# LayerNormed residual block: two routed low-rank FFNs around a median-pruned gated FFN

A Trainium2 kernel in raw Bass, and a series of changes to it. Each change is traced through the code, then its result is given.

The rows of `x` are processed in tiles of 128, and each tile, loaded and normalized beforehand, passes through three consecutive steps of `emit`: the first routed low-rank FFN with the gate and up products, then seven rounds of median search on the gate magnitudes, then the down product and the second routed FFN. All engines run the same step sequence, four steps unrolled, a hardware loop of two steps per trip, and an unrolled tail. Weights and activations are split into fp16 high and low parts, so each chunk of a product is three PE matmuls accumulated in one of eight PSUM banks. Scalar makes the high parts, activations and sign counts, Vector makes the low parts, routing, search and residual sums, Pool makes the inverse standard deviations and Sync moves data. Crossings between engines are ordered by named semaphores, most of which count up over the tiles, and Vector's own dependent instructions are ordered mostly by `dve_chain`.

## The inputs

The reference program's inputs, by name, type and shape:

~~~text
L0_attn_x: float32 [8, 256, 512]
L0_attn_w_gate: float32 [1376, 512]
L0_attn_w_up: float32 [1376, 512]
L0_attn_w_down: float32 [512, 1376]
L0_ffn_A: float32 [64, 16, 512]
L0_ffn_B: float32 [64, 512, 16]
L0_ffn_Wr: float32 [64, 512]
~~~

## The kernel

This version passes the check below.

~~~python
from contextlib import ExitStack
import concourse.bass as bass
from concourse import mybir
ALU = mybir.AluOpType
ACT = mybir.ActivationFunctionType
AX = mybir.AxisListType
F32 = mybir.dt.float32
F16 = mybir.dt.float16
BF16 = mybir.dt.bfloat16
I32 = mybir.dt.int32
P = 128
BANK = 512
EPS = 1e-5
TOPK = 16
NEG = -3.0e38
ROUNDS = 7
DAMP = (1.0, 0.9, 0.6, 0.5, 0.4, 0.4)
GUESS = 5.7715e-4
SPACING = 8.95e-7
class Matrix:
    def __init__(self, name, chunks, width, per_piece, last_rows, stage, at, bank):
        self.name, self.chunks, self.width = name, chunks, width
        self.pieces = []
        c = 0
        while c < chunks:
            if last_rows < P and c == chunks - 1:
                self.pieces.append((c, 1, last_rows))
                c += 1
                continue
            n = min(per_piece, (chunks - 1 if last_rows < P else chunks) - c)
            self.pieces.append((c, n, P))
            c += n
        self.stage, self.at, self.bank = stage, at, bank
class Chain:
    def __init__(self, engine, sem):
        self.engine, self.sem, self.base, self.count = engine, sem, 0, 0
    def __call__(self, instruction, wait=None):
        instruction.then_inc(self.sem, 1)
        self.count += 1
        if wait is None:
            self.engine.wait_ge(self.sem, self.base + self.count)
        else:
            wait(self.engine, self.sem, self.base + self.count)
def build(nc, x, w_r, w_a, w_b, w_g, w_u, w_d, out):
    N, D = x.shape
    KE, KR, I = w_r.shape[1], w_a.shape[1], w_g.shape[1]
    RANK = KR // KE
    NT = N // P
    DC, RC, IC = D // P, KR // P, -(-I // P)
    IPAD = IC * P
    LAST = I - (IC - 1) * P
    ZEROED = I // 2
    assert 2 * ZEROED == I and D == BANK and KR == 2 * BANK
    SQRT_D_BITS = 10
    XS = float(2 ** SQRT_D_BITS)
    GATE_S = 2.0 ** -15
    VAL_S = 2.0 ** -45
    LOOP_FROM, LOOP_TO = 4, NT - 2
    assert (LOOP_TO - LOOP_FROM) % 2 == 0
    MR = Matrix("r", DC, KE, DC, P, 0, 4 * KR, 7)
    MA = Matrix("a", DC, KR, 1, P, 0, 0, 5)
    MB = Matrix("b", RC, D, 2, P, 1, 0, 1)
    MG = Matrix("g", DC, I, 1, P, 0, 0, 2)
    MU = Matrix("u", DC, I, 1, P, 1, 0, 5)
    MD = Matrix("d", IC, D, 2, LAST, 0, 0, 1)
    MATS = [MR, MA, MB, MG, MU, MD]
    dram = {"r": w_r, "a": w_a, "b": w_b, "g": w_g, "u": w_u, "d": w_d}
    with ExitStack() as ctx:
        def sb(name, shape, dt):
            return ctx.enter_context(nc.sbuf_tensor(name, shape, dt))
        def sem(name):
            return ctx.enter_context(nc.semaphore(name))
        ps = ctx.enter_context(nc.psum_tensor("ps", [P, 8 * BANK], F32))
        def bank(b, n=BANK, lo=0):
            return ps[:, b * BANK + lo:b * BANK + lo + n]
        hi = {m.name: sb(f"w_{m.name}_hi", [P, m.chunks, m.width], F16) for m in MATS}
        lo = {m.name: sb(f"w_{m.name}_lo", [P, m.chunks, m.width], F16) for m in MATS}
        stages = [sb("stage0", [P, IC * BANK], F32), sb("stage1", [P, IC * BANK], F32)]
        val = [stages[1][:, IPAD * b:IPAD * (b + 1)] for b in range(2)]
        cand = stages[1][:, 2 * IPAD:2 * IPAD + I]
        mag = [sb(f"mag{b}", [P, I], F32) for b in range(2)]
        gate = sb("gate", [P, I], F32)
        keep = sb("keep", [P, I], F16)
        signs = sb("signs", [P, I], BF16)
        squares = [signs[:, :], keep[:, :].bitcast(BF16)]
        xin = [sb(f"xin{b}", [P, D], F32) for b in range(2)]
        x1 = [sb(f"x1_{b}", [P, D], F32) for b in range(2)]
        x2 = sb("x2", [P, D], F32)
        y = [sb(f"y{b}", [P, D], F32) for b in range(2)]
        normed = {j: sb(f"normed{j}", [P, D], F32) for j in (1, 2, 3)}
        xt_hi = {j: sb(f"xt_hi{j}", [P, DC, P], F16) for j in (1, 2, 3)}
        xt_lo = {j: sb(f"xt_lo{j}", [P, DC, P], F16) for j in (1, 2, 3)}
        routed = sb("routed", [P, KR], F32)
        pt_hi = sb("pt_hi", [P, RC, P], F16)
        pt_lo = sb("pt_lo", [P, RC, P], F16)
        vt_hi = sb("vt_hi", [P, IC, P], F16)
        vt_lo = sb("vt_lo", [P, IC, P], F16)
        ident = sb("ident", [P, P], F32)
        ones = sb("ones", [P, P], BF16)
        scores = sb("scores", [P, KE], F32)
        work1 = sb("work1", [P, KE], F32)
        work2 = sb("work2", [P, KE], F32)
        expd = sb("expd", [P, KE], F32)
        chosen = sb("chosen", [P, KE], F32)
        weight = sb("weight", [P, KE], F32)
        flags = sb("flags", [P, 32], F32)
        flags_t = sb("flags_t", [P, 32], F32)
        small = sb("small", [P, 64], F32)
        ints = sb("ints", [P, 16], I32)
        stats = {j: sb(f"stats{j}", [P, 6], F32) for j in (1, 2, 3)}
        mv = {j: sb(f"mv{j}", [P, 2], F32) for j in (1, 2, 3)}
        cols = {}
        def col(name, n=1, t=small):
            if name not in cols:
                cols[name] = cols.get("#", 0)
                cols["#"] = cols[name] + n
                assert cols["#"] <= 64
            return t[:, cols[name]:cols[name] + n]
        top_a, top_b, cand8, evens = (col(n, 8) for n in ("top_a", "top_b", "cand8", "evens"))
        neg_max, total, inv_total = col("neg_max"), col("total"), col("inv_total")
        mag_sum, step, thr, bal, off, far, move = (
            col(n) for n in ("mag_sum", "step", "thr", "bal", "off", "far", "move"))
        kth, above = col("kth"), col("above")
        unscale_r, unscale_f, unscale_g, unscale_m = (
            col(n) for n in ("unscale_r", "unscale_f", "unscale_g", "unscale_m"))
        scale = {m.name: col("scale_" + m.name) for m in MATS}
        half_exp = {m.name: col("half_exp_" + m.name) for m in MATS}
        norm2 = col("norm2")
        exp_sum = col("exp_sum")
        rvar = {j: sb(f"rvar{j}", [P, 2], F32) for j in (1, 2, 3)}
        neg_half = sb("neg_half", [P, 1], F32)
        flagged = ints[:, 8:9]
        x_loaded = [sem(f"x_loaded{b}") for b in range(2)]
        stored = [sem(f"stored{b}") for b in range(2)]
        w_loaded = {m.name: [sem(f"w_{m.name}_loaded{n}") for n in range(len(m.pieces))]
                    for m in MATS}
        const_made = sem("const_made")
        squared, norm_summed, scale_made = sem("squared"), sem("norm_summed"), sem("scale_made")
        w_hi_made, w_lo_made = sem("w_hi_made"), sem("w_lo_made")
        var_ready = {j: sem(f"var_ready{j}") for j in (1, 2, 3)}
        rstd_half = sem("rstd_half")
        rstd_ready = {j: sem(f"rstd_ready{j}") for j in (1, 2, 3)}
        normed_ready = {j: sem(f"normed_ready{j}") for j in (1, 2, 3)}
        xt_turned = {j: sem(f"xt_turned{j}") for j in (1, 2, 3)}
        xt_hi_ready = {j: sem(f"xt_hi_ready{j}") for j in (1, 2, 3)}
        xt_lo_ready = {j: sem(f"xt_lo_ready{j}") for j in (1, 2, 3)}
        scores_done = {j: sem(f"scores_done{j}") for j in (1, 3)}
        experts_done = {j: sem(f"experts_done{j}") for j in (1, 3)}
        max_ready = {j: sem(f"max_ready{j}") for j in (1, 3)}
        exp_ready = {j: sem(f"exp_ready{j}") for j in (1, 3)}
        routed_ready = {j: sem(f"routed_ready{j}") for j in (1, 3)}
        pt_turned = {j: sem(f"pt_turned{j}") for j in (1, 3)}
        pt_hi_ready = {j: sem(f"pt_hi_ready{j}") for j in (1, 3)}
        pt_lo_ready = {j: sem(f"pt_lo_ready{j}") for j in (1, 3)}
        ffn1_done, down_done, ffn3_done = sem("ffn1_done"), sem("down_done"), sem("ffn3_done")
        x1_ready, out_read = sem("x1_ready"), sem("out_read")
        gate_done, up_done = sem("gate_done"), sem("up_done")
        tanh_ready, gate_ready, mag_ready = sem("tanh_ready"), sem("gate_ready"), sem("mag_ready")
        thr_ready, counted = sem("thr_ready"), sem("counted")
        val_ready, kept_ready = sem("val_ready"), sem("kept_ready")
        vt_turned, vt_hi_ready, vt_lo_ready = (
            sem("vt_turned"), sem("vt_hi_ready"), sem("vt_lo_ready"))
        dve_chain = sem("dve_chain")
        def pieces_before(m):
            return sum(len(k.pieces) for k in MATS[:MATS.index(m)])
        def stage(m, c, n, rows):
            a = stages[m.stage][0:rows, m.at + c * m.width:m.at + (c + n) * m.width]
            return a.rearrange("p (c w) -> p c w", c=n)
        def nth(t, parity):
            return 8 * (t - parity) + 16
        def wait_apart(engine, semaphore, value):
            if not isinstance(value, int):
                value = engine.to_reg(value)
                engine.wait_ge(const_made, 4)
            engine.wait_ge(semaphore, value)
        def loop_steps(engine, emit, chain=None, per_step=0):
            for i in range(LOOP_FROM):
                emit(i, i % 2, i)
            if chain is not None:
                chain.base, before, chain.count = chain.count, chain.count, 0
            with engine.Fori(LOOP_FROM, LOOP_TO, 2) as i:
                if chain is not None:
                    chain.base = i * per_step + (before - LOOP_FROM * per_step)
                emit(i, 0, LOOP_FROM)
                emit(i + 1, 1, LOOP_FROM)
                if chain is not None:
                    assert chain.count == 2 * per_step, chain.count
            if chain is not None:
                chain.base, chain.count = before + (LOOP_TO - LOOP_FROM) * per_step, 0
            for i in range(LOOP_TO, NT + 2):
                emit(i, i % 2, i)
        def parts(like):
            return like < NT, like + 1 < NT, 1 <= like <= NT, like >= 2
        block = ctx.enter_context(nc.Block())
        @block.sync
        def _(sp):
            def load_x(i, b, like):
                if like >= 2:
                    sp.wait_ge(x1_ready, i - 1)
                sp.dma_start(xin[b][:, :], x[bass.ds(i * P, P), :]).then_inc(x_loaded[b], 16)
            def load_w(m, after=None):
                if after is not None:
                    sp.wait_ge(w_hi_made, pieces_before(after) + len(after.pieces))
                    sp.wait_ge(w_lo_made, pieces_before(after) + len(after.pieces))
                for n, (c, k, rows) in enumerate(m.pieces):
                    src = dram[m.name][c * P:c * P + (k - 1) * P + rows, :]
                    sp.dma_start(stage(m, c, k, rows), src.rearrange("(c p) w -> p c w", c=k)
                                 ).then_inc(w_loaded[m.name][n], 16)
            def emit(i, b, like):
                cur, nxt, med, mid = parts(like)
                if like == 0:
                    load_w(MG, MA)
                    load_w(MU, MB)
                    load_w(MD, MG)
                if nxt and like >= 1:
                    load_x(i + 1, 1 - b, like + 1)
                if mid:
                    sp.wait_ge(out_read, 2 * i)
                    sp.dma_start(out[bass.ds((i - 2) * P, P), :], y[b][:, :]).then_inc(stored[b], 16)
            load_x(0, 0, 0)
            load_w(MR)
            load_w(MA)
            load_x(1, 1, 1)
            load_w(MB)
            loop_steps(sp, emit)
            for b in range(2):
                sp.wait_ge(stored[b], nth(NT - 2 + b, b))
        @block.gpsimd
        def _(pool):
            pool.memset(ones[:, :], 1.0).then_inc(const_made, 1)
            pool.memset(neg_half[:, :], -0.5).then_inc(const_made, 1)
            pool.memset(ident[:, :], 0.0).then_inc(const_made, 1)
            pool.wait_ge(const_made, 3)
            pool.affine_select(out=ident[:, :], in_=ident[:, :], compare_op=ALU.not_equal, fill=1.0,
                               base=0, pattern=[[-1, P]], channel_multiplier=1
                               ).then_inc(const_made, 1)
            def rstd(j, t, turn):
                wait_apart(pool, var_ready[j], t + 1)
                pool.tensor_scalar(rvar[j][:, 0:1], mv[j][:, 1:2], EPS, XS ** -2, ALU.add, ALU.mult
                                   ).then_inc(rstd_half, 1)
                pool.wait_ge(rstd_half, turn)
                pool.tensor_tensor(rvar[j][:, 1:2], rvar[j][:, 0:1], neg_half[:, :], ALU.pow
                                   ).then_inc(rstd_ready[j], 1)
            def emit(i, b, like):
                cur, nxt, med, mid = parts(like)
                if like < 2:
                    before = 1 + 2 * i
                elif like < NT:
                    before = 3 * i - 1
                else:
                    before = 2 * NT - 2 + i
                n = 0
                if mid:
                    n += 1
                    rstd(3, i - 2, before + n)
                if cur:
                    n += 1
                    rstd(2, i, before + n)
                if nxt:
                    n += 1
                    rstd(1, i + 1, before + n)
            rstd(1, 0, 1)
            loop_steps(pool, emit)
        @block.tensor
        def _(pe):
            def three(dst, m, k, cols, x_hi, x_lo, start, stop):
                w_hi, w_lo = hi[m.name][:, k, cols], lo[m.name][:, k, cols]
                pe.matmul(dst, x_hi, w_hi, start=start, stop=False)
                pe.matmul(dst, x_lo, w_hi, start=False, stop=False)
                return pe.matmul(dst, x_hi, w_lo, start=False, stop=stop)
            def norms(m):
                for n, (c, k, rows) in enumerate(m.pieces):
                    turn = pieces_before(m) + n
                    pe.wait_ge(squared, turn + 1)
                    sq = squares[turn % 2]
                    for q in range(k):
                        for o in range(0, m.width, BANK):
                            w = min(BANK, m.width - o)
                            mm = pe.matmul(bank(m.bank + o // BANK, w), ones[0:rows, :],
                                           sq[0:rows, q * m.width + o:q * m.width + o + w],
                                           start=c + q == 0, stop=c + q == m.chunks - 1)
                    mm.then_inc(norm_summed, 1)
            def split_done(m):
                pe.wait_ge(w_hi_made, pieces_before(m) + len(m.pieces))
                pe.wait_ge(w_lo_made, pieces_before(m) + len(m.pieces))
            def turn_x(j, t):
                pe.wait_ge(normed_ready[j], t + 1)
                for c in range(DC):
                    mm = pe.transpose(bank(0, P, c * P), normed[j][:, c * P:(c + 1) * P],
                                      ident[:, :])
                mm.then_inc(xt_turned[j], 1)
            def turn_p(j, t, first):
                pe.wait_ge(routed_ready[j], t + 1)
                for c in range(RC):
                    mm = pe.transpose(bank(first + c // 4, P, (c % 4) * P),
                                      routed[:, c * P:(c + 1) * P], ident[:, :])
                    if c % 4 == 3:
                        mm.then_inc(pt_turned[j], 1)
            def turn_v(i, b, like):
                pe.wait_ge(kept_ready, i - 1)
                if like <= NT:
                    pe.wait_ge(gate_ready, i)
                for c in range(IC):
                    mm = pe.transpose(bank(2 + c // 4, P, (c % 4) * P),
                                      val[b][:, c * P:(c + 1) * P], ident[:, :])
                    if c % 4 == 3 or c == IC - 1:
                        mm.then_inc(vt_turned, 1)
            def wait_xt(j, t):
                pe.wait_ge(xt_hi_ready[j], t + 1)
                pe.wait_ge(xt_lo_ready[j], t + 1)
            def experts(j, hook=None):
                for k in range(DC):
                    mm = three(bank(7, KE), MR, k, slice(0, KE), xt_hi[j][:, k, :],
                               xt_lo[j][:, k, :], k == 0, k == DC - 1)
                mm.then_inc(scores_done[j], 1)
                for o in range(2):
                    for k in range(DC):
                        if hook is not None and o == 1 and k == 2:
                            hook()
                        mm = three(bank(5 + o), MA, k, slice(o * BANK, (o + 1) * BANK),
                                   xt_hi[j][:, k, :], xt_lo[j][:, k, :], k == 0, k == DC - 1)
                mm.then_inc(experts_done[j], 1)
            def combine(j, t, dst, done, hook=None):
                for c in range(RC):
                    if c % 4 == 0:
                        pe.wait_ge(pt_hi_ready[j], 2 * t + c // 4 + 1)
                        pe.wait_ge(pt_lo_ready[j], 2 * t + c // 4 + 1)
                    if hook is not None and c == 6:
                        hook()
                    mm = three(dst, MB, c, slice(0, D), pt_hi[:, c, :], pt_lo[:, c, :],
                               c == 0, c == RC - 1)
                mm.then_inc(done, 1)
            def wide(m, first, hook=None):
                for o in range(0, I, BANK):
                    w = min(BANK, I - o)
                    if hook is not None and o == 2 * BANK:
                        hook()
                    for k in range(DC):
                        mm = three(bank(first + o // BANK, w), m, k, slice(o, o + w),
                                   xt_hi[2][:, k, :], xt_lo[2][:, k, :], k == 0, k == DC - 1)
                return mm
            def down(i, hook):
                for c in range(IC):
                    if c % 4 == 0:
                        pe.wait_ge(vt_hi_ready, 3 * (i - 2) + c // 4 + 1)
                        pe.wait_ge(vt_lo_ready, 3 * (i - 2) + c // 4 + 1)
                    if c == 0:
                        pe.wait_ge(out_read, 2 * i - 2)
                    if c == 8:
                        hook()
                    mm = three(bank(1), MD, c, slice(0, D), vt_hi[:, c, :], vt_lo[:, c, :],
                               c == 0, c == IC - 1)
                mm.then_inc(down_done, 1)
            def emit(i, b, like):
                cur, nxt, med, mid = parts(like)
                if mid:
                    turn_v(i, b, like)
                if cur:
                    wait_xt(1, i)
                    if like >= 1:
                        pe.wait_ge(val_ready, i)
                    experts(1)
                if mid:
                    down(i, (lambda: turn_p(1, i, 5)) if cur else (lambda: None))
                elif cur:
                    turn_p(1, i, 5)
                if like == 0:
                    norms(MB)
                    split_done(MB)
                if cur:
                    if like >= 1:
                        pe.wait_ge(gate_ready, i)
                    combine(1, i, bank(4), ffn1_done,
                            (lambda: turn_x(3, i - 2)) if mid else None)
                elif mid:
                    turn_x(3, i - 2)
                if mid:
                    wait_xt(3, i - 2)
                    experts(3, (lambda: turn_x(2, i)) if cur else None)
                elif cur:
                    turn_x(2, i)
                if like == 0:
                    norms(MG)
                    split_done(MG)
                if cur:
                    wait_xt(2, i)
                    wide(MG, 2).then_inc(gate_done, 1)
                    if like == 0:
                        norms(MU)
                        split_done(MU)
                    if mid:
                        pe.wait_ge(routed_ready[3], i - 1)
                    def turn_last():
                        pe.wait_ge(gate_ready, i + 1)
                        turn_p(3, i - 2, 2)
                    wide(MU, 5, turn_last if mid else None).then_inc(up_done, 1)
                elif mid:
                    turn_p(3, i - 2, 2)
                if nxt:
                    turn_x(1, i + 1)
                if like == 0:
                    norms(MD)
                    split_done(MD)
                if mid:
                    pe.wait_ge(out_read, 2 * i - 1)
                    combine(3, i - 2, bank(1), ffn3_done)
            pe.wait_ge(const_made, 4)
            norms(MR)
            norms(MA)
            turn_x(1, 0)
            split_done(MR)
            split_done(MA)
            loop_steps(pe, emit)
        @block.scalar
        def _(act):
            def square(m):
                for n, (c, k, rows) in enumerate(m.pieces):
                    turn = pieces_before(m) + n
                    act.wait_ge(w_loaded[m.name][n], 16)
                    if turn >= 2:
                        act.wait_ge(norm_summed, turn - 1)
                    act.activation(
                        squares[turn % 2][0:rows, 0:k * m.width].rearrange("p (c w) -> p c w", c=k),
                        stage(m, c, k, rows), ACT.Square).then_inc(squared, 1)
            def split_hi(m):
                act.wait_ge(scale_made, MATS.index(m) + 1)
                for c, k, rows in m.pieces:
                    act.activation(hi[m.name][0:rows, c:c + k, :], stage(m, c, k, rows), ACT.Copy,
                                   scale=scale[m.name][0:rows, :]).then_inc(w_hi_made, 1)
            def xt_to_hi(j, t):
                act.wait_ge(xt_turned[j], t + 1)
                act.activation(xt_hi[j][:, :, :], bank(0).rearrange("p (c t) -> p c t", c=DC),
                               ACT.Copy).then_inc(xt_hi_ready[j], 1)
            def pt_to_hi(j, t, first):
                for h in range(2):
                    act.wait_ge(pt_turned[j], 2 * t + h + 1)
                    act.activation(pt_hi[:, 4 * h:4 * h + 4, :],
                                   bank(first + h).rearrange("p (c t) -> p c t", c=4),
                                   ACT.Copy).then_inc(pt_hi_ready[j], 1)
            def count(i, b, n):
                act.wait_ge(thr_ready, ROUNDS * (i - 1) + n + 1)
                act.activation(signs[:, :], mag[1 - b][:, :], ACT.Sign, bias=thr, scale=-1.0,
                               accum_out=bal).then_inc(counted, 1)
            def exps(j, t):
                act.wait_ge(max_ready[j], t + 1)
                act.activation(expd[:, :], scores[:, :], ACT.Exp, bias=neg_max, scale=unscale_r
                               ).then_inc(exp_ready[j], 1)
            def emit(i, b, like):
                cur, nxt, med, mid = parts(like)
                def median(n):
                    if med:
                        count(i, b, n)
                if mid:
                    for h in range(3):
                        w = min(4, IC - 4 * h)
                        act.wait_ge(vt_turned, 3 * (i - 2) + h + 1)
                        act.activation(vt_hi[:, 4 * h:4 * h + w, :],
                                       bank(2 + h, w * P).rearrange("p (c t) -> p c t", c=w),
                                       ACT.Copy).then_inc(vt_hi_ready, 1)
                median(0)
                if cur:
                    exps(1, i)
                median(1)
                if like == 0:
                    square(MB)
                    split_hi(MB)
                if cur:
                    pt_to_hi(1, i, 5)
                median(2)
                median(3)
                if mid:
                    xt_to_hi(3, i - 2)
                if like == 0:
                    square(MG)
                if cur:
                    xt_to_hi(2, i)
                if like == 0:
                    split_hi(MG)
                median(4)
                if mid:
                    exps(3, i - 2)
                median(5)
                median(6)
                if like == 0:
                    square(MU)
                if cur:
                    act.wait_ge(gate_done, i + 1)
                    if like >= 1:
                        act.wait_ge(val_ready, i)
                    act.activation(gate[:, :], bank(2, I), ACT.Tanh, scale=unscale_g
                                   ).then_inc(tanh_ready, 1)
                if like == 0:
                    split_hi(MU)
                if cur:
                    act.wait_ge(gate_ready, i + 1)
                    act.activation(mag[b][:, :], gate[:, :], ACT.Abs, accum_out=mag_sum
                                   ).then_inc(mag_ready, 1)
                if mid:
                    pt_to_hi(3, i - 2, 2)
                if nxt:
                    xt_to_hi(1, i + 1)
                if like == 0:
                    square(MD)
                    split_hi(MD)
            square(MR)
            square(MA)
            split_hi(MR)
            split_hi(MA)
            xt_to_hi(1, 0)
            loop_steps(act, emit)
        @block.vector
        def _(dve):
            link = Chain(dve, dve_chain)
            def make_scale(m):
                dve.wait_ge(norm_summed, pieces_before(m) + len(m.pieces))
                read = dve.tensor_reduce(norm2, bank(m.bank, m.width), AX.X, ALU.max)
                if m.bank == 1:
                    read.then_inc(out_read, 1)
                    dve.wait_ge(out_read, 1 if m is MB else 2)
                else:
                    link(read)
                link(dve.tensor_scalar(ints[:, 0:1], norm2.bitcast(I32), 23, None,
                                       ALU.logical_shift_right))
                link(dve.tensor_scalar(ints[:, 1:2], ints[:, 0:1], 1, None, ALU.add))
                link(dve.tensor_scalar(ints[:, 2:3], ints[:, 1:2], 1, None,
                                       ALU.logical_shift_right))
                link(dve.tensor_scalar(half_exp[m.name], ints[:, 2:3], 1.0, None, ALU.mult))
                link(dve.tensor_scalar(ints[:, 3:4], ints[:, 2:3], -1.0, 205.0, ALU.mult, ALU.add))
                dve.tensor_scalar(scale[m.name].bitcast(I32), ints[:, 3:4], 23, None,
                                  ALU.logical_shift_left).then_inc(scale_made, 1)
                dve.wait_ge(scale_made, MATS.index(m) + 1)
            def make_unscale(dst, names, plus):
                total_exp = half_exp[names[0]]
                for n in names[1:]:
                    link(dve.tensor_tensor(exp_sum, total_exp, half_exp[n], ALU.add))
                    total_exp = exp_sum
                link(dve.tensor_scalar(ints[:, 4:5], total_exp, float(plus), 0.0, ALU.add, ALU.max))
                link(dve.tensor_scalar(dst.bitcast(I32), ints[:, 4:5], 23, None,
                                       ALU.logical_shift_left))
            def split_lo(m):
                for n, (c, k, rows) in enumerate(m.pieces):
                    dve.wait_ge(w_hi_made, pieces_before(m) + n + 1)
                    dve.scalar_tensor_tensor(
                        out=lo[m.name][0:rows, c:c + k, :], in0=stage(m, c, k, rows),
                        scalar=scale[m.name][0:rows, :], in1=hi[m.name][0:rows, c:c + k, :],
                        op0=ALU.mult, op1=ALU.subtract).then_inc(w_lo_made, 1)
                dve.wait_ge(w_lo_made, pieces_before(m) + len(m.pieces))
            def norm_stats(j, src):
                link(dve.bn_stats(stats[j][:, :], src), wait_apart)
                dve.bn_aggr(mv[j][:, :], stats[j][:, :]).then_inc(var_ready[j], 1)
            def norm_apply(j, t, src):
                dve.wait_ge(rstd_ready[j], t + 1)
                dve.tensor_scalar(normed[j][:, :], src, mv[j][:, 0:1], rvar[j][:, 1:2],
                                  ALU.subtract, ALU.mult).then_inc(normed_ready[j], 1)
            def xt_to_lo(j, t):
                dve.wait_ge(xt_hi_ready[j], t + 1)
                dve.tensor_tensor(xt_lo[j][:, :, :], bank(0).rearrange("p (c t) -> p c t", c=DC),
                                  xt_hi[j][:, :, :], ALU.subtract).then_inc(xt_lo_ready[j], 1)
            def pt_to_lo(j, t, first):
                for h in range(2):
                    dve.wait_ge(pt_hi_ready[j], 2 * t + h + 1)
                    dve.tensor_tensor(pt_lo[:, 4 * h:4 * h + 4, :],
                                      bank(first + h).rearrange("p (c t) -> p c t", c=4),
                                      pt_hi[:, 4 * h:4 * h + 4, :],
                                      ALU.subtract).then_inc(pt_lo_ready[j], 1)
            def choose(j, t):
                dve.wait_ge(scores_done[j], t + 1)
                link(dve.tensor_copy(scores[:, :], bank(7, KE)), wait_apart)
                link(dve.max(top_a, scores[:, :]))
                dve.tensor_scalar(neg_max, top_a[:, 0:1], unscale_r, -1.0, ALU.mult, ALU.mult
                                  ).then_inc(max_ready[j], 1)
                link(dve.match_replace(out=work1[:, :], in_to_replace=top_a,
                                       in_values=scores[:, :], imm_value=NEG), wait_apart)
                link(dve.max(top_b, work1[:, :]), wait_apart)
                link(dve.match_replace(out=work2[:, :], in_to_replace=top_b,
                                       in_values=work1[:, :], imm_value=NEG))
            def route(j, t):
                dve.wait_ge(exp_ready[j], t + 1)
                link(dve.scalar_tensor_tensor(out=chosen[:, :], in0=work2[:, :], scalar=NEG / 2,
                                              in1=expd[:, :], op0=ALU.is_lt, op1=ALU.mult,
                                              accum_out=total))
                link(dve.reciprocal(inv_total, total))
                link(dve.tensor_scalar(weight[:, :], chosen[:, :], inv_total, GATE_S,
                                       ALU.mult, ALU.mult))
                dve.wait_ge(experts_done[j], t + 1)
                dve.tensor_tensor(
                    routed[:, :].rearrange("p (k r) -> p k r", r=RANK),
                    ps[:, 5 * BANK:5 * BANK + KR].rearrange("p (k r) -> p k r", r=RANK),
                    weight[:, :].unsqueeze(2).to_broadcast([P, KE, RANK]),
                    ALU.mult).then_inc(routed_ready[j], 1)
            def search(i, n):
                dve.wait_ge(counted, ROUNDS * (i - 1) + n + 1)
                link(dve.tensor_scalar(off, bal, -7.0, None, ALU.add))
                link(dve.tensor_scalar(far, off, off, 7.5 ** 2, ALU.mult, ALU.is_gt))
                link(dve.scalar_tensor_tensor(out=move, in0=off, scalar=far, in1=step,
                                              op0=ALU.mult, op1=ALU.mult))
                dve.scalar_tensor_tensor(out=thr, in0=move, scalar=DAMP[n], in1=thr,
                                         op0=ALU.mult, op1=ALU.add).then_inc(thr_ready, 1)
            def bisect(m):
                found, bit, trial, grown = (ints[:, c:c + 1] for c in (9, 10, 11, 12))
                dve.memset(found, 0)
                dve.memset(bit, 1 << 30)
                dve.drain()
                with dve.Fori(0, 31):
                    dve.tensor_tensor(trial, found, bit, ALU.bitwise_or)
                    dve.drain()
                    dve.tensor_scalar(keep[:, :], m, trial.bitcast(F32), None, ALU.is_lt, ALU.add,
                                      accum_out=above)
                    dve.drain()
                    dve.tensor_scalar(far, above, float(ZEROED) - 0.5, None, ALU.is_lt)
                    dve.drain()
                    dve.scalar_tensor_tensor(out=grown, in0=bit, scalar=far, in1=bit,
                                             op0=ALU.mult, op1=ALU.min)
                    dve.drain()
                    dve.tensor_tensor(found, found, grown, ALU.bitwise_or)
                    dve.tensor_scalar(bit, bit, 1, None, ALU.logical_shift_right)
                    dve.drain()
                exact = found.bitcast(F32)
                run = [cand.bitcast(F16)[:, h * I:(h + 1) * I] for h in range(2)]
                dve.tensor_scalar(keep[:, :], m, exact, None, ALU.is_lt, ALU.add, accum_out=above)
                dve.tensor_scalar(run[0], m, exact, None, ALU.is_equal)
                dve.drain()
                dve.tensor_scalar(off, above, -1.0, float(ZEROED), ALU.mult, ALU.add)
                s, src = 1, 0
                while s < I:
                    dve.tensor_tensor(run[1 - src][:, s:I], run[src][:, s:I], run[src][:, 0:I - s],
                                      ALU.add)
                    dve.tensor_copy(run[1 - src][:, 0:s], run[src][:, 0:s])
                    dve.drain()
                    s, src = 2 * s, 1 - src
                dve.tensor_scalar(run[1 - src], m, exact, None, ALU.is_equal)
                dve.drain()
                dve.scalar_tensor_tensor(out=run[src], in0=run[src], scalar=off, in1=run[1 - src],
                                         op0=ALU.is_gt, op1=ALU.mult)
                dve.drain()
                dve.scalar_tensor_tensor(out=keep[:, :], in0=m, scalar=exact, in1=run[src],
                                         op0=ALU.is_gt, op1=ALU.add)
                dve.drain()
            def select(i, b):
                m = mag[1 - b][:, :]
                dve.wait_ge(counted, ROUNDS * i)
                link(dve.scalar_tensor_tensor(out=cand, in0=m, scalar=thr, in1=m,
                                              op0=ALU.is_lt, op1=ALU.mult), wait_apart)
                link(dve.max(cand8, cand))
                link(dve.scalar_tensor_tensor(out=top_a, in0=evens, scalar=bal, in1=cand8,
                                              op0=ALU.is_equal, op1=ALU.mult, accum_out=kth))
                link(dve.tensor_scalar(keep[:, :], m, kth, None, ALU.is_gt, ALU.add,
                                       accum_out=above))
                link(dve.tensor_scalar(flags[:, 0:1], above, float(I - ZEROED), None,
                                       ALU.not_equal))
                link(dve.transpose(flags_t[:, :], flags[:, :]))
                link(dve.tensor_reduce(flagged, flags_t[:, :], AX.X, ALU.max), wait_apart)
                bad = [dve.value_load(flagged[q:q + 1, :], min_val=0, max_val=1)
                       for q in range(0, P, 32)]
                with dve.If(bad[0] + bad[1] + bad[2] + bad[3] != 0):
                    bisect(m)
            def emit(i, b, like):
                cur, nxt, med, mid = parts(like)
                def median(n):
                    if med:
                        search(i, n)
                if mid:
                    for h in range(3):
                        w = min(4, IC - 4 * h)
                        dve.wait_ge(vt_hi_ready, 3 * (i - 2) + h + 1)
                        dve.tensor_tensor(vt_lo[:, 4 * h:4 * h + w, :],
                                          bank(2 + h, w * P).rearrange("p (c t) -> p c t", c=w),
                                          vt_hi[:, 4 * h:4 * h + w, :],
                                          ALU.subtract).then_inc(vt_lo_ready, 1)
                median(0)
                if cur:
                    choose(1, i)
                    route(1, i)
                median(1)
                if like == 0:
                    make_scale(MB)
                    make_unscale(unscale_f, "ab", -24)
                    split_lo(MB)
                if cur:
                    pt_to_lo(1, i, 5)
                median(2)
                if mid:
                    dve.wait_ge(down_done, i - 1)
                    dve.scalar_tensor_tensor(out=x2[:, :], in0=bank(1), scalar=unscale_m,
                                             in1=x1[b][:, :], op0=ALU.mult, op1=ALU.add
                                             ).then_inc(out_read, 1)
                    dve.wait_ge(out_read, 2 * i - 1)
                    norm_stats(3, x2[:, :])
                median(3)
                if mid:
                    norm_apply(3, i - 2, x2[:, :])
                    xt_to_lo(3, i - 2)
                if cur:
                    dve.wait_ge(ffn1_done, i + 1)
                    dve.scalar_tensor_tensor(out=x1[b][:, :], in0=bank(4), scalar=unscale_f,
                                             in1=xin[b][:, :], op0=ALU.mult, op1=ALU.add
                                             ).then_inc(x1_ready, 1)
                    dve.wait_ge(x1_ready, i + 1)
                    norm_stats(2, x1[b][:, :])
                    norm_apply(2, i, x1[b][:, :])
                median(4)
                if like == 0:
                    make_scale(MG)
                    make_unscale(unscale_g, "g", 38)
                if cur:
                    xt_to_lo(2, i)
                if like == 0:
                    split_lo(MG)
                if mid:
                    choose(3, i - 2)
                    route(3, i - 2)
                median(5)
                if nxt:
                    dve.wait_ge(x_loaded[1 - b], nth(i + 1, 1 - b))
                    norm_stats(1, xin[1 - b][:, :])
                if med:
                    select(i, b)
                if nxt:
                    norm_apply(1, i + 1, xin[1 - b][:, :])
                if like == 0:
                    make_scale(MU)
                if cur:
                    dve.wait_ge(tanh_ready, i + 1)
                    dve.scalar_tensor_tensor(out=gate[:, :], in0=gate[:, :], scalar=1.0,
                                             in1=bank(2, I), op0=ALU.add, op1=ALU.mult
                                             ).then_inc(gate_ready, 1)
                if like == 0:
                    split_lo(MU)
                    for v in val:
                        link(dve.memset(v[:, I:IPAD], 0.0))
                if med:
                    dve.tensor_tensor(val[1 - b][:, 0:I], val[1 - b][:, 0:I], keep[:, :], ALU.mult
                                      ).then_inc(kept_ready, 1)
                if mid:
                    pt_to_lo(3, i - 2, 2)
                if cur:
                    dve.wait_ge(gate_ready, i + 1)
                    dve.wait_ge(up_done, i + 1)
                    dve.scalar_tensor_tensor(out=val[b][:, 0:I], in0=gate[:, :], scalar=VAL_S,
                                             in1=bank(5, I), op0=ALU.mult, op1=ALU.mult
                                             ).then_inc(val_ready, 1)
                    dve.wait_ge(mag_ready, i + 1)
                    link(dve.tensor_scalar(step, mag_sum, -SPACING / 2, None, ALU.mult))
                    dve.tensor_scalar(thr, mag_sum, GUESS, None, ALU.mult).then_inc(thr_ready, 1)
                if nxt:
                    xt_to_lo(1, i + 1)
                if like == 0:
                    make_scale(MD)
                    make_unscale(unscale_m, "gud", -83)
                    split_lo(MD)
                if mid:
                    dve.wait_ge(ffn3_done, i - 1)
                    if like >= 4:
                        dve.wait_ge(stored[b], nth(i - 4, b))
                    dve.scalar_tensor_tensor(out=y[b][:, :], in0=bank(1), scalar=unscale_f,
                                             in1=x2[:, :], op0=ALU.mult, op1=ALU.add
                                             ).then_inc(out_read, 1)
            link(dve.memset(flags[:, :], 0.0))
            for j in range(8):
                link(dve.memset(evens[:, j:j + 1], 2.0 * j))
            if LAST < P:
                link(dve.memset(hi["d"][LAST:P, IC - 1, :], 0.0))
                link(dve.memset(lo["d"][LAST:P, IC - 1, :], 0.0))
            dve.wait_ge(x_loaded[0], nth(0, 0))
            norm_stats(1, xin[0][:, :])
            norm_apply(1, 0, xin[0][:, :])
            make_scale(MR)
            make_unscale(unscale_r, "r", 39)
            make_scale(MA)
            split_lo(MR)
            split_lo(MA)
            xt_to_lo(1, 0)
            loop_steps(dve, emit, link, STEP_LINKS)
STEP_LINKS = 45
def kernel(**inputs):
    import numpy as np
    import concourse.bacc as bacc
    from concourse.bass_utils import run_bass_kernel_spmd
    x = np.ascontiguousarray(inputs["L0_attn_x"])
    B, S, D = x.shape
    a, b = inputs["L0_ffn_A"], inputs["L0_ffn_B"]
    K, R, _ = a.shape
    arrays = {
        "x": x.reshape(B * S, D),
        "w_r": np.ascontiguousarray(np.transpose(inputs["L0_ffn_Wr"])),
        "w_a": np.ascontiguousarray(np.transpose(np.reshape(a, (K * R, D)))),
        "w_b": np.ascontiguousarray(np.reshape(np.transpose(b, (0, 2, 1)), (K * R, D))),
        "w_g": np.ascontiguousarray(np.transpose(inputs["L0_attn_w_gate"])),
        "w_u": np.ascontiguousarray(np.transpose(inputs["L0_attn_w_up"])),
        "w_d": np.ascontiguousarray(np.transpose(inputs["L0_attn_w_down"])),
    }
    nc = bacc.Bacc("TRN2", target_bir_lowering=False, num_devices=1)
    args = [nc.dram_tensor(k, v.shape, mybir.dt.from_np(v.dtype), kind="ExternalInput").ap()
            for k, v in arrays.items()]
    args.append(nc.dram_tensor("out", (B * S, D), F32, kind="ExternalOutput").ap())
    build(nc, *args)
    r = run_bass_kernel_spmd(nc, [arrays], core_ids=[0])
    return np.reshape(r.results[0]["out"], (B, S, D))
~~~

## The check

Each version is built for the chip and then run in the instruction-level simulator with its race detector on. The run must end, and the outputs must be finite and agree with the reference within bounds. A version can fail by a data race (a PSUM bank conflict among them), a semaphore race, a deadlock, NaN or inf, wrong values, a read of memory that it has not written, or a refusal by the build. The simulator fills memory that was never written with NaN and refuses most reads of bytes that still belong to an earlier tile.

## Change 1, to the kernel above

~~~diff
--- before.py
+++ after.py
@@ -570,7 +570,7 @@
                 dve.tensor_scalar(neg_max, top_a[:, 0:1], unscale_r, -1.0, ALU.mult, ALU.mult
                                   ).then_inc(max_ready[j], 1)
                 link(dve.match_replace(out=work1[:, :], in_to_replace=top_a,
-                                       in_values=scores[:, :], imm_value=NEG), wait_apart)
+                                       in_values=bank(7, KE), imm_value=NEG), wait_apart)
                 link(dve.max(top_b, work1[:, :]), wait_apart)
                 link(dve.match_replace(out=work2[:, :], in_to_replace=top_b,
                                        in_values=work1[:, :], imm_value=NEG))
~~~

The `in_values` argument of the first `match_replace` in `choose` is now `bank(7, KE)` in PSUM instead of the SBUF copy `scores`. Two things are to be checked: whether every later PE write into bank 7, in `experts`, `norms(MU)` or `wide(MU, ...)`, is ordered after this read, and whether bank 7 holds the same values that `top_a` was taken from, with no other engine in that bank meanwhile.

Vector issues the changed `match_replace` under `link(..., wait_apart)`, so the read has completed before `dve.max(top_b, work1[:, :])`, and long before `route` increments `routed_ready[j]`. After `experts(1)`, PE's next write into bank 7 is in `experts(3, ...)`, or in steps 0 and 1 in `norms(MU)` or `wide(MU, 5, ...)`. `turn_p(1, i, 5)` precedes all three and waits for `routed_ready[1]` at `i + 1`. After `experts(3, ...)` comes `wide(MU, ...)`, behind `pe.wait_ge(routed_ready[3], i - 1)`. Without `cur`, `turn_p(3, i - 2, 2)` waits for the same count before the next step's `experts(3, ...)`. Each write follows the read.

`scores` is an fp32 copy of the fp32 `bank(7, KE)`, taken after `scores_done[j]`, which is on the last matmul into that bank. From there until the `routed_ready[j]` wait, PE writes only banks 0 to 6: 5 and 6 in `experts`, 1 in `down`, 0 in the hook, 2 to 4 in `wide(MG, 2)`. Scalar's `exps` reads `scores` in SBUF. Bank 7 therefore still holds the bits from which `top_a` was taken, and Vector is alone in it.

Verdict: it passes the check.

Result: the version passed the check.

## Change 2, to the kernel above

~~~diff
--- before.py
+++ after.py
@@ -443,7 +443,7 @@
                                accum_out=bal).then_inc(counted, 1)
             def exps(j, t):
                 act.wait_ge(max_ready[j], t + 1)
-                act.activation(expd[:, :], scores[:, :], ACT.Exp, bias=neg_max, scale=unscale_r
+                act.activation(expd[:, :], bank(7, KE), ACT.Exp, bias=neg_max, scale=unscale_r
                                ).then_inc(exp_ready[j], 1)
             def emit(i, b, like):
                 cur, nxt, med, mid = parts(like)
~~~

The `Exp` activation in `exps` now takes its input from `bank(7, KE)` in PSUM instead of from the SBUF copy `scores`. Two things are to be checked: whether the wait on `max_ready[j]` puts Vector's own read of bank 7 in `choose` before this one, and whether each later PE write into bank 7 is ordered after `exp_ready[j]` through `xt_lo_ready` or `routed_ready`.

In `choose`, `dve.tensor_copy(scores[:, :], bank(7, KE))` is under `link`, so Vector waits for its completion before `dve.max(top_a, ...)` and before the `tensor_scalar` that increments `max_ready[j]`. Scalar's `act.wait_ge(max_ready[j], t + 1)` therefore puts Vector's only read of these scores in the bank first. Vector's next instructions, two `match_replace` and one `max`, work on SBUF, and `route` then waits for `exp_ready[j]`. The Trainium skill's "PSUM — Partial Sum Buffer" makes two engines in one bank and quadrant at once an error; Scalar is alone here. It may read fp32 there.

`route` increments `routed_ready[j]` only after `dve.wait_ge(exp_ready[j], t + 1)`. For `j` = 1, `turn_p(1, i, 5)` waits for that count on PE before `experts(3, ...)`, `norms(MU)` or `wide(MU, 5, ...)` can write bank 7. For `j` = 3, `pe.wait_ge(routed_ready[3], i - 1)` stands before `wide(MU, ...)`, and in the steps without `cur`, `turn_p(3, i - 2, 2)` waits before the next `experts(3, ...)`. Until those waits PE writes banks 0 to 6 only, so no write meets the `Exp` read.

Verdict: it passes the check.

Result: the version passed the check.

## Change 3, to the kernel above

~~~diff
--- before.py
+++ after.py
@@ -678,7 +678,6 @@
                     split_lo(MB)
                 if cur:
                     pt_to_lo(1, i, 5)
-                median(2)
                 if mid:
                     dve.wait_ge(down_done, i - 1)
                     dve.scalar_tensor_tensor(out=x2[:, :], in0=bank(1), scalar=unscale_m,
@@ -689,6 +688,8 @@
                 median(3)
                 if mid:
                     norm_apply(3, i - 2, x2[:, :])
+                median(4)
+                if mid:
                     xt_to_lo(3, i - 2)
                 if cur:
                     dve.wait_ge(ffn1_done, i + 1)
~~~

In Vector's `emit`, the call `median(2)` is removed and a call `median(4)` is added between `norm_apply(3, ...)` and `xt_to_lo(3, ...)`, with the later `median(4)` kept. Two things are to be checked: whether each `search` waits for a `counted` value that `count` can reach on the `thr_ready` increments already made, and whether Scalar can reach `count` for round 4 without work Vector issues after the added call.

`search(i, n)` waits for `counted` at `7 * (i - 1) + n + 1` and then adds one to `thr_ready`; `count(i, b, n)` waits for `thr_ready` at the same number and adds one to `counted`. Step 1 is the first with `med`. `thr_ready` is then 1, from the `GUESS` line of step 0. Rounds 0 and 1 bring `thr_ready` to 3 and `counted` to 2, and Scalar's `count` for round 2 brings `counted` to 3.

Vector has no `median(2)` now and goes to `median(3)`, which waits for `counted` at 4. Only `count` for round 3 can supply that, and it waits for `thr_ready` at 4, which only Vector, now stalled, can raise. Each engine waits for the other, `norm_stats(2, ...)` stays behind the stalled call, and Pool waits on `var_ready[2]`.

The added `median(4)` holds a second fault. Scalar reaches round 4 only after `xt_to_hi(2, i)`, whose `xt_turned[2]` needs `norm_apply(2, i, ...)`, issued by Vector after the added call. It stands behind `median(3)` in the same step, so the missing round 2 stops Vector first.

Verdict: it deadlocks.

Result: the version deadlocked.

~~~text
DeadlockException: Deadlock detected!
simulate(): machine quiescent with 46 timeline(s) still parked — deadlock:
  core 0 I-178: parked on SemWait { wait: SyncWait { sync_type: semaphore, id: 134, ant_name: Some("var_ready2"), wait_mode: sem_ge_imm, wait_value: Some(2), wait_reg: None }, receive_overhead_ns: 35 }
  core 0 I-180: parked on DeviceAcquire { device: Engine { engine: Pool, component: WAIT_STAGE }, role: OTHER, parts: DeviceParts { mask: 65535, mode: 0 } }
  core 0 I-182: parked on DeviceAcquire { device: Engine { engine: Pool, component: WAIT_STAGE }, role: OTHER, parts: DeviceParts { mask: 65535, mode: 0 } }
  core 0 I-184: parked on DeviceAcquire { device: Engine { engine: Pool, component: WAIT_STAGE }, role: OTHER, parts: DeviceParts { mask: 65535, mode: 0 } }
[cut]
~~~

## Change 4, to the kernel above

~~~diff
--- before.py
+++ after.py
@@ -296,10 +296,9 @@
                                       routed[:, c * P:(c + 1) * P], ident[:, :])
                     if c % 4 == 3:
                         mm.then_inc(pt_turned[j], 1)
-            def turn_v(i, b, like):
+            def turn_v(i, b):
                 pe.wait_ge(kept_ready, i - 1)
-                if like <= NT:
-                    pe.wait_ge(gate_ready, i)
+                pe.wait_ge(gate_ready, i)
                 for c in range(IC):
                     mm = pe.transpose(bank(2 + c // 4, P, (c % 4) * P),
                                       val[b][:, c * P:(c + 1) * P], ident[:, :])
@@ -354,7 +353,7 @@
             def emit(i, b, like):
                 cur, nxt, med, mid = parts(like)
                 if mid:
-                    turn_v(i, b, like)
+                    turn_v(i, b)
                 if cur:
                     wait_xt(1, i)
                     if like >= 1:
@@ -467,9 +466,9 @@
                 if cur:
                     pt_to_hi(1, i, 5)
                 median(2)
+                if mid:
+                    xt_to_hi(3, i - 2)
                 median(3)
-                if mid:
-                    xt_to_hi(3, i - 2)
                 if like == 0:
                     square(MG)
                 if cur:
~~~

The wait on `gate_ready` in `turn_v` loses its condition `like <= NT`, and Scalar's `xt_to_hi(3, i - 2)` moves from after `median(3)` to before it. Two things are to be checked: whether `gate_ready` reaches `i` in every step that calls `turn_v`, the last included, and whether `xt_turned[3]` can rise before Scalar has run `count` for round 3.

`gate_ready` gets one increment per step with `cur`, from Vector's `gate` line, so steps 0 to `i - 1` make it `i` and its total is `NT`. `turn_v` runs in steps 2 to `NT + 1`. Through step `NT` the wait for `i` can be met; in step `NT + 1` it asks for `NT + 1`, one more than is ever made. That is a fault, but it lies in the last step.

Scalar's `xt_to_hi(3, i - 2)` first runs in step 2 and waits for `xt_turned[3]` at 1. That comes from `turn_x(3, 0)` on PE, which waits for `normed_ready[3]` at 1. Vector raises it in `norm_apply(3, 0, ...)`, which stands after `median(3)`. There `search(2, 3)` waits for `counted` at 7 + 3 + 1 = 11. Step 1 left `counted` at 7 and rounds 0 to 2 of step 2 bring it to 10.

The eleventh increment is `count` for round 3, which Scalar now issues behind `xt_to_hi(3, 0)`. Scalar waits for PE, PE for Vector, Vector for Scalar. The circle closes in step 2, before the last step is reached.

Verdict: it deadlocks.

Result: the version deadlocked.

~~~text
DeadlockException: Deadlock detected!
simulate(): machine quiescent with 58 timeline(s) still parked — deadlock:
  core 0 I-190: parked on SemWait { wait: SyncWait { sync_type: semaphore, id: 134, ant_name: Some("var_ready2"), wait_mode: sem_ge_imm, wait_value: Some(3), wait_reg: None }, receive_overhead_ns: 35 }
  core 0 I-192: parked on DeviceAcquire { device: Engine { engine: Pool, component: WAIT_STAGE }, role: OTHER, parts: DeviceParts { mask: 65535, mode: 0 } }
  core 0 I-194: parked on DeviceAcquire { device: Engine { engine: Pool, component: WAIT_STAGE }, role: OTHER, parts: DeviceParts { mask: 65535, mode: 0 } }
  core 0 I-196: parked on DeviceAcquire { device: Engine { engine: Pool, component: WAIT_STAGE }, role: OTHER, parts: DeviceParts { mask: 65535, mode: 0 } }
[cut]
~~~

## Change 5, to the kernel above

~~~diff
--- before.py
+++ after.py
@@ -450,6 +450,10 @@
                 def median(n):
                     if med:
                         count(i, b, n)
+                median(0)
+                if cur:
+                    exps(1, i)
+                median(1)
                 if mid:
                     for h in range(3):
                         w = min(4, IC - 4 * h)
@@ -457,10 +461,7 @@
                         act.activation(vt_hi[:, 4 * h:4 * h + w, :],
                                        bank(2 + h, w * P).rearrange("p (c t) -> p c t", c=w),
                                        ACT.Copy).then_inc(vt_hi_ready, 1)
-                median(0)
-                if cur:
-                    exps(1, i)
-                median(1)
+                median(2)
                 if like == 0:
                     square(MB)
                     split_hi(MB)
~~~

In Scalar's `emit`, the `vt_hi` copies move behind `median(0)`, `exps(1, i)` and `median(1)`, and a `median(2)` call is added after them, with the later `median(2)` kept. Two things are to be checked: whether `max_ready[1]` can rise before Scalar has raised `vt_hi_ready` for the step, and whether `counted` rises exactly `ROUNDS` times per step, each `bal` being read before the next `count`.

Vector's step with `mid` begins with the `vt_lo` lines, which wait for `vt_hi_ready`; `choose(1, i)`, which raises `max_ready[1]`, comes after them. Scalar now runs `exps(1, i)`, which waits for `max_ready[1]`, ahead of the `vt_hi` copies that raise `vt_hi_ready`. That is a circle, but `mid` first holds in step 2.

Step 1 already has `med`, and there Scalar issues `count(1, b, 2)` twice. Both wait for `thr_ready` at 0 + 2 + 1 = 3, which `search(1, 1)` supplies after waiting for `counted` at 2. Normally the next `count` needs a `thr_ready` that Vector makes only after waiting for the previous `counted`; that wait orders the writes of `signs` and `bal`. The second call lacks it. `pt_to_hi(1, 1, 5)` lies between, but its `pt_turned[1]` goes back to `route(1, 1)`, which Vector issued before `search(1, 1)`, so it orders nothing after the first call's completion.

The second write of `signs` is therefore unordered against the first: a data race in step 1, before the circle. `counted` also becomes 4, so `search(1, 3)` can pass without round 3's count, and `bal` may be rewritten under `search(1, 2)`.

Verdict: it fails with a data race.

Result: the version failed with a data race.

~~~text
RaceCondition: Single-core race (core 0)
WRITE(signs) without proper synchronization with prior op WRITE(signs) which is Activation instruction #58, but this WRITE is only synchronized with Activation instructions through #57.
Prior Instruction I-2942 : ACT Activation wait:S[thr_ready]>=3 out=[dt.bfloat16@signs_set:[[1376, 128], [1, 1376]], dt.float32@small_set+38:[[64, 128], [1, 1]]] in=[dt.float32@mag0_set:[[1376, 128], [1, 1376]], dt.float32@small_set+37:[[64, 128], [1, 1]], -1, 0] func=ActivationFunctionType.Sign  update:S[counted]++1
[cut]
~~~

## Change 6, to the kernel above

~~~diff
--- before.py
+++ after.py
@@ -353,13 +353,13 @@
                 mm.then_inc(down_done, 1)
             def emit(i, b, like):
                 cur, nxt, med, mid = parts(like)
-                if mid:
-                    turn_v(i, b, like)
                 if cur:
                     wait_xt(1, i)
                     if like >= 1:
                         pe.wait_ge(val_ready, i)
-                    experts(1)
+                    experts(1, (lambda: turn_v(i, b, like)) if mid else None)
+                elif mid:
+                    turn_v(i, b, like)
                 if mid:
                     down(i, (lambda: turn_p(1, i, 5)) if cur else (lambda: None))
                 elif cur:
~~~

When a step has both `cur` and `mid`, `turn_v` now runs as the hook inside `experts(1, ...)` instead of before it. Two things are to be checked: whether the waits and matmuls now ahead of `turn_v` need nothing that Vector or Scalar produces only after `vt_turned`, and whether the transposes into banks 2 to 4 leave the open accumulation in bank 6 intact and follow all earlier reads of those banks.

Ahead of the hook PE now waits for `xt_hi_ready[1]` and `xt_lo_ready[1]` at `i + 1` and for `val_ready` at `i`. Scalar and Vector issue all of those in step `i - 1`, in `xt_to_hi(1, ...)`, `xt_to_lo(1, ...)` and the `val` line. `turn_v` itself waits for `kept_ready` at `i - 1` and `gate_ready` at `i`, also from step `i - 1`. Scalar's first wait in step `i` is `vt_turned` and Vector's is `vt_hi_ready`; no matmul in `experts(1, ...)` depends on either, so PE reaches the hook.

The hook runs at `o == 1`, `k == 2`, with the group in bank 6 open. The `IC` transposes write banks 2, 3 and 4, and by the Trainium skill's "PSUM — Partial Sum Buffer" they clear written bits only there. The Tanh and `gate` reads of `bank(2, I)` are covered by `gate_ready` at `i`. The reads of banks 2 and 3 by `pt_to_hi(3, ...)` and `pt_to_lo(3, ...)` were waited for in the last step's `combine(3, ...)`. `down`, then `combine(1, i, bank(4), ...)`, still come after `turn_v`, and `down` waits for all three `vt` pieces.

Verdict: it passes the check.

Result: the version passed the check.
